# A change to a kernel

A Trainium2 kernel in raw Bass. Each change is traced through the code before it is run; then its result is given, and at the end why.

## The inputs

The reference program's inputs, by name, type and shape:

~~~text
x: float32 [8, 512, 512]
ctx_1024: float32 [8, 77, 512]
L0_xattn_Wq: float32 [512, 512]
L0_xattn_bq: float32 [512]
L0_xattn_Wk: float32 [512, 512]
L0_xattn_bk: float32 [512]
L0_xattn_Wv: float32 [512, 512]
L0_xattn_bv: float32 [512]
L0_xattn_Wo: float32 [512, 512]
L0_xattn_bo: float32 [512]
L0_ffn_ln1_weight: float32 [512]
L0_ffn_ln1_bias: float32 [512]
L0_ffn_ln2_weight: float32 [512]
L0_ffn_ln2_bias: float32 [512]
L0_ffn_qkv_weight: float32 [768, 512]
L0_ffn_proj_weight: float32 [512, 512]
L0_ffn_router_weight: float32 [512, 8]
L0_ffn_moe_w1: float32 [8, 512, 1024]
L0_ffn_moe_w2: float32 [8, 1024, 512]
~~~

## The kernel

This version passes the check below. Parts that the changes do not touch are left out, as marked.

~~~python
from contextlib import ExitStack
import concourse.bass as bass
from concourse import mybir
F32 = mybir.dt.float32
F32R = mybir.dt.float32r
I32 = mybir.dt.int32
F16 = mybir.dt.float16
ALU = mybir.AluOpType
ACT = mybir.ActivationFunctionType
X = mybir.AxisListType.X
P = 128
S = 8
L = 512
D = 512
KT = D // P
# ... lines 16 to 21 left out
NC = L // P
NT = S * NC
N = S * L
E = 8
# ... lines 26 to 29 left out
NBLK = E * BPE
GB = 2
GPE = BPE // GB
NG = E * GPE
EPS = 1e-5
SCALE = float(DH) ** -0.5
MASKED = -2.0 ** 100
TB = 32
FX = 7
# ... lines 39 to 45 stand in the diff
for _name, _n in SMALL_WIDTHS:
    SMALL_PLACES[_name] = (SMALL, _n)
    SMALL += _n
CONST_WIDTHS = (("ranks", E), ("number", NT), ("one", 1), ("ramp", P))
# ... lines 50 to 67 left out
def need(engine, sem, value):
    if not isinstance(value, int) or value > 0:
        engine.wait_ge(sem, value)
# ... lines 71 to 78 left out
def build(nc, a, out):
# ... lines 80 to 84 left out
    with whole:
# ... lines 86 to 88 left out
            def sb(name, shape, dt=F32):
                return stack.enter_context(nc.sbuf_tensor(name, shape, dt))
            return sb
        sb = keeper(whole)
        logits = sb("logits", [P, NT, E])
        tops = sb("tops", [P, NT, 8])
# ... lines 95 to 98 left out
        with lasting:
            weights = expert_weights(a, keeper(lasting), sem)
# ... lines 101 to 110 left out
        with main:
            build_main(nc, a, x2d, mid, out2d, z2d, small, logits, tops, choice, rows, weights, groups, keeper(main), sem)
        experts = ExitStack()
        with experts:
            build_experts(nc, out2d, z2d, small, rows, weights, groups, keeper(experts), sem)
LP = 4
FF = LP + 10
# ... lines 118 to 125 stand in the diff
def psum_jobs(i):
    tx, tq, tp, tw = tile(i, 1), tile(i, 2), tile(i, LP), tile(i, LP + 1)
    fz, fq, fs, fo, ft, fr = (tile(i, FF + n) for n in range(6))
    free = 1 if i < FF else 0
# ... lines 130 to 138 left out
def psum_plan():
# ... lines 140 to 147 left out
    for i in range(STEPS):
        if i == LATE:
            take(("place", 0, 0), [3])
            take(("table", 0, 0), [2])
        for kind, t, j, half in psum_jobs(i):
            if kind == "s":
                take((kind, t, j), [0, 1, 2, 3])
            else:
                take((kind, t, j), [4 * half + turn[half] % (2 if half == 0 and i >= LATE else 4)])
                turn[half] += 1
    return place, ousted
def build_main(nc, a, x2d, mid, out2d, z2d, small, logits, tops, choice, row_table, weights, groups, sb, sem):
    ident, ln1w, ln1b, ln2w, ln2b, bq, bk, mask, blocks = (
        small[n] for n in ("ident", "ln1w", "ln1b", "ln2w", "ln2b", "bq", "bk", "mask", "blocks"))
    wr = small["wr"].rearrange("p (k e) -> p k e", e=E)
    wq = [sb("wq_hi", [P, KT, D], F32R), sb("wq_lo", [P, KT, D], F32R)]
# ... lines 164 to 172 left out
    pT = sb("pT", [SK, 4, 4, P])
    oT = [sb("oT_hi", [P, KT, P], F32R), sb("oT_lo", [P, KT, P], F32R)]
    x2 = sb("x2", [P, 2, D])
    wqkv = [sb("wqkv_hi", [P, KT, QKV], F32R), sb("wqkv_lo", [P, KT, QKV], F32R)]
# ... lines 177 to 183 stand in the diff
    aT = [sb("aT_hi", [P, KT, P], F32R), sb("aT_lo", [P, KT, P], F32R)]
    shared_space = sb("ctx_then_block", [P, KT * S * SK + KT * D])
    def part(start, shape):
        size = 1
# ... lines 188 to 204 left out
    rk = h1[:, :, 0:D]
    rpj = h1[:, :, 0:D]
    rq = fx[:, 0:4, :]
    rqkv = fx[:, 0:6, :].rearrange("p a d -> p (a d)").rearrange("p (k n) -> p k n", k=KT)
# ... lines 209 to 220 stand in the diff
    with main_psum:
        ps = main_psum.enter_context(nc.psum_tensor("main_ps", [P, 8, 512], F32))
        small_in, wv_in, wq_in, wo_in, qkv_in, pj_in, bias_in, tok_in = (
            sem(n) for n in ("small_in", "wv_in", "wq_in", "wo_in", "qkv_in", "pj_in", "bias_in", "tok_in"))
# ... lines 225 to 227 left out
        fx_in = [sem(f"fx_in{n}") for n in range(FX)]
        x2_out = [sem(f"x2_out{n}") for n in range(2)]
        z2_out = [sem(f"z2_out{n}") for n in range(4)]
        base_out = [sem(f"base_out{n}") for n in range(FX)]
        names = ("tok_done key_mm key_done val_mm val_done wq_hi wq_lo wo_hi wo_lo piece_hi piece_lo "
                 "stat_x rstd_x normed_x xt_mm xt_hi xt_lo q_mm q_evac s_mm shifted exp_done rec_done shared pt_mm "
                 "pt_evac pv_mm o_hi o_lo wo_mm bias_x x2_done stat_f rstd_f shift_f z_done zt_mm y_done z_hi z_lo "
                 "qkv_mm q_turned k_turned v_kept v_spread s2_mm s2_sub exp2 rec2_done shared2 p2t_mm p2t_evac "
                 "o2_mm ao_done a_hi a_lo pj_mm h0_done h1_done stat_h rstd_h z2_done base_done z2t_mm y2_done "
                 "lg_mm lg_evac cleared dve_link pool_link "
                 "consts_done counted gap gap_exp weighed prefixed found blks act_rows hots tabled xg_cleared dist").split()
# ... lines 239 to 241 left out
        read_out = {
# ... lines 243 to 250 left out
            "lg": lambda t, j: (s["lg_evac"], t + 1), "wo": lambda t, j: (s["x2_done"], t + 1),
# ... lines 252 to 262 left out
        def link(engine, name, counter, instruction):
            counter[0] += 1
            instruction.then_inc(s[name], 1)
            engine.wait_ge(s[name], counter[0])
        def split_matmuls(pe, dst, lhs, rhs):
            for k in range(KT):
                for n, (l, r) in enumerate(PASSES):
                    last = pe.matmul(dst, lhs(l, k), rhs(r, k), start=k == 0 and n == 0,
# ... lines 271 to 281 left out
        def chosen(i, lag):
            for n, (at, first_tile, end) in enumerate(CHOICES):
                if at + lag == i:
                    return n, first_tile, end
            return None
# ... lines 287 to 289 left out
        def _(sp):
            def load_x(t):
                need(sp, s["xt_mm"], t - 2)
                sp.dma_start(xa[:, t % 3, :], x2d[row0(t):row0(t) + P, :]).then_inc(xa_in[t % 3], 16)
            for k in range(KT):
                sp.dma_start(cT[:, k, :], a["ctx_columns"][:, k, :]).then_inc(keys_in[k], 16)
                sp.dma_start(rk[:, k, :], a["wk_rows"][:, k, :]).then_inc(keys_in[k], 16)
                if k == 0:
                    load_x(0)
                    sp.dma_start(small["all"], a["small"]).then_inc(small_in, 16)
            load_x(1)
            sp.dma_start(rq, a["wq_rows"]).then_inc(wq_in, 16)
            sp.dma_start(rv, a["wv_rows"]).then_inc(wv_in, 16)
            sp.dma_start(ro, a["wo_rows"]).then_inc(wo_in, 16)
            sp.wait_ge(s["wq_lo"], 1)
            sp.dma_start(rqkv, a["qkv_rows"]).then_inc(qkv_in, 16)
            sp.wait_ge(s["key_mm"], 8)
            sp.dma_start(rpj, a["proj_rows"]).then_inc(pj_in, 16)
            for i in range(STEPS):
                if i + 2 < NT:
                    load_x(i + 2)
                t = tile(i, LP)
                if t is not None:
                    need(sp, s["x2_done"], t - 1)
                    sp.dma_start(xc[:, t % 2, :], x2d[row0(t):row0(t) + P, :]).then_inc(xc_in[t % 2], 16)
                f = tile(i, FF + 6)
                if f is not None:
                    sp.wait_ge(s["weighed"], f + 1)
                    for j in range(4):
                        sp.dma_start(block_rows(z2d, f, j), h1[TB * j:TB * (j + 1), f % 4, :])\
                          .then_inc(z2_out[f % 4], 16)
                f = tile(i, FF + 5)
                if f is not None:
                    sp.wait_ge(s["base_done"], f + 1)
                    for j in range(4):
                        sp.dma_start(block_rows(out2d, f, j), fx[TB * j:TB * (j + 1), f % FX, :])\
                          .then_inc(base_out[f % FX], 16)
                t = tile(i, LP + 1)
                if t is not None:
                    sp.wait_ge(s["x2_done"], t + 1)
                    sp.dma_start(mid[row0(t):row0(t) + P, :], x2[:, t % 2, :]).then_inc(x2_out[t % 2], 16)
                f = tile(i, FF - 2)
                if f is not None:
                    for n in range(2):
                        sp.wait_ge(x2_out[n], 16 * 4 * (f // 8 + 1))
                    sp.wait_ge(s["piece_lo"], 8)
                    need(sp, base_out[f % FX], 64 * (f // FX))
                    for j in range(4):
                        sp.dma_start(fx[TB * j:TB * (j + 1), f % FX, :], block_rows(mid, f, j))\
                          .then_inc(fx_in[f % FX], 16)
                if i == LATE - 1:
# ... lines 341 to 349 stand in the diff
                sp.wait_ge(z2_out[f % 4], 64 * (f // 4 + 1))
# ... lines 351 to 361 stand in the diff
                    for half in range(2):
                        pool.wait_ge(s["rec_done"], 2 * t + half + 1)
                        shares = pr[:, t % 2, 2 * half:2 * half + 2, :, :].rearrange("p b g k -> p (b g) k")
                        pool.tensor_tensor(shares, shares, bc(rec[:, t % 2, 8 * half:8 * half + 8], 2, [P, 8, SK]),
                                           ALU.mult).then_inc(s["shared"], 1)
# ... lines 367 to 380 stand in the diff
                f = tile(i, FF)
                if f is not None:
                    pool.wait_ge(s["z_hi"], f + 1)
                    need(pool, s["qkv_mm"], 2 * (f - 1))
                    pool.tensor_tensor(zT[f % 2][1][:, :, :], y, zT[f % 2][0][:, :, :].bitcast(F32), ALU.subtract)\
                        .then_inc(s["z_lo"], 1)
                f = tile(i, FF + 2)
                if f is not None:
# ... lines 389 to 392 left out
                    pool.tensor_tensor(vbd[:, :, :, :],
                                       bc(vn[:, f % 2, :].rearrange("p (g d) -> p g d", g=NKV), 2, shape),
                                       blocks.unsqueeze(1).unsqueeze(3).to_broadcast(shape), ALU.mult)\
                        .then_inc(s["v_spread"], 1)
                t = tile(i, LP)
                if t is not None:
                    pool.wait_ge(bias_in, 32)
                    pool.wait_ge(xc_in[t % 2], 16 * (t // 2 + 1))
                    pool.tensor_tensor(xc[:, t % 2, :], xc[:, t % 2, :], bo[:, :], ALU.add).then_inc(s["bias_x"], 1)
                f = tile(i, FF + 2)
                if f is not None:
                    pool.wait_ge(s["rec2_done"], f + 1)
                    pool.tensor_tensor(p2, p2, bc(rec2[:, f % 2, :], 2, [P, 16, TB]), ALU.mult)\
                        .then_inc(s["shared2"], 1)
                f = tile(i, FF + 5)
# ... lines 408 to 416 stand in the diff
                                            ALU.mult))
                    pool.tensor_scalar(h1[:, f % 4, D:ZW], same[:, :], share[:, 1:2], None, ALU.max)\
                        .then_inc(s["weighed"], 1)
                f = tile(i, FF - 1)
                if f is not None:
                    pool.wait_ge(s["stat_f"], f + 1)
# ... lines 423 to 432 stand in the diff
                if piece is not None:
                    n, raw, halves, _ = piece
                    pool.wait_ge(s["piece_hi"], n + 1)
                    pool.tensor_tensor(halves[1], raw, halves[0].bitcast(F32), ALU.subtract).then_inc(s["piece_lo"], 1)
                if i == 11:
                    pool.wait_ge(s["val_mm"], S)
                    pool.memset(kbd, 0.0).then_inc(s["cleared"], 1)
# ... lines 440 to 456 stand in the diff
                    act.wait_ge(s["xt_mm"], t + 1)
# ... lines 458 to 464 stand in the diff
                    act.wait_ge(wo_in, 16)
                    act.activation(wo[0][:, :, :], ro, ACT.Copy).then_inc(s["wo_hi"], 1)
                t = tile(i, LP)
                if t is not None:
                    for j in range(4):
                        act.wait_ge(s["pt_mm"], 4 * t + j + 1)
                        need(act, s["pv_mm"], t)
                        act.activation(pT[:, j, :, :],
                                       bank("pt", t, j)[0:SK, :].rearrange("p (g n) -> p g n", g=4),
                                       ACT.Copy).then_inc(s["pt_evac"], 1)
                f = tile(i, FF + 3)
                if f is not None:
                    act.wait_ge(s["p2t_mm"], f + 1)
                    need(act, s["o2_mm"], f)
                    act.activation(p2T, parts(bank("p2t", f)), ACT.Copy).then_inc(s["p2t_evac"], 1)
                f = tile(i, FF)
                if f is not None:
# ... lines 482 to 484 left out
                    for k in range(KT):
                        act.activation(y[:, k, :], bank("zt", f)[:, k * P:(k + 1) * P], ACT.Identity,
                                       bias=ln1b[:, k:k + 1], scale=ln1w[:, k:k + 1]).then_inc(s["y_done"], 1)
                    act.wait_ge(s["y_done"], 4 * f + 4)
                    need(act, s["qkv_mm"], 2 * (f - 1))
                    act.activation(zT[f % 2][0][:, :, :], y, ACT.Copy).then_inc(s["z_hi"], 1)
# ... lines 491 to 499 left out
                f = tile(i, FF + 3)
                if f is not None:
                    act.wait_ge(s["shift_f"], f + 1)
                    need(act, z2_out[f % 4], 64 * (f // 4))
                    need(act, s["z2t_mm"], f - 3)
                    need(act, s["piece_lo"], 8)
                    act.activation(h1[:, f % 4, 0:D], fx[:, f % FX, :], ACT.Identity, bias=shift[:, f % 8:f % 8 + 1],
                                   scale=rf[:, f % 8:f % 8 + 1]).then_inc(s["h0_done"], 1)
                f = tile(i, FF + 2)
                if f is not None:
                    act.wait_ge(s["s2_sub"], f + 1)
                    act.activation(p2, p2, ACT.Exp, scale=SCALE).then_inc(s["exp2"], 1)
                f = tile(i, FF + 3)
                if f is not None:
                    act.wait_ge(s["ao_done"], f + 1)
                    need(act, s["pj_mm"], f)
                    act.activation(aT[0][:, :, :], parts(ao), ACT.Copy).then_inc(s["a_hi"], 1)
                t = tile(i, 2)
                if t is not None:
                    for half in range(2):
                        act.wait_ge(s["shifted"], 2 * t + half + 1)
                        shares = pr[:, t % 2, 2 * half:2 * half + 2, :, :]
                        act.activation(shares, shares, ACT.Exp, scale=SCALE).then_inc(s["exp_done"], 1)
                f = tile(i, FF + 5)
                if f is not None:
                    act.wait_ge(s["lg_mm"], f + 1)
                    act.activation(logits[:, f, :], bank("lg", f)[:, 0:E], ACT.Copy).then_inc(s["lg_evac"], 1)
                f = tile(i, FF + 1)
                if f is not None:
                    act.wait_ge(s["qkv_mm"], 2 * f + 2)
                    need(act, s["v_spread"], f - 1)
                    act.activation(vn[:, f % 2, :], bank("qkv", f, 1)[:, P:2 * P], ACT.Copy).then_inc(s["v_kept"], 1)
                f = tile(i, FF + 5)
                if f is not None:
                    act.wait_ge(s["gap"], f + 1)
                    need(act, s["weighed"], f - 1)
                    act.activation(ex[:, f % 2:f % 2 + 1], gap[:, :], ACT.Exp).then_inc(s["gap_exp"], 1)
                f = tile(i, FF + 4)
                if f is not None:
                    act.wait_ge(s["z2t_mm"], f + 1)
                    need(act, s["lg_mm"], f)
                    for k in range(KT):
                        act.activation(y2[:, k, :], bank("z2t", f)[:, k * P:(k + 1) * P], ACT.Identity,
                                       bias=ln2b[:, k:k + 1], scale=ln2w[:, k:k + 1]).then_inc(s["y2_done"], 1)
                t = tile(i, LP)
                if t is not None:
                    act.wait_ge(s["pv_mm"], t + 1)
                    need(act, s["wo_mm"], t)
                    act.activation(oT[0][:, :, :], parts(bank("pv", t)), ACT.Copy).then_inc(s["o_hi"], 1)
                piece = weight_piece(i)
                if piece is not None:
                    n, raw, halves, arrived = piece
                    act.wait_ge(arrived, 16)
                    act.activation(halves[0], raw, ACT.Copy).then_inc(s["piece_hi"], 1)
                if i == LATE:
                    act.wait_ge(const_in, 32)
# ... lines 556 to 563 stand in the diff
                distance = choice["distance"][:, b % 2, :, :]
                need(act, s["act_rows"], b - 1)
                for n in range(BY_ACT):
                    t = part_no * BATCH + n
                    last = act.activation(distance[:, n, :], choice["ramp"], ACT.Abs, bias=choice["row"][:, k, t:t + 1],
                                          scale=-1.0)
# ... lines 570 to 572 left out
                act.activation(choice["hot_row"][:, b % 2, 0:BY_ACT, :], distance, ACT.Relu,
                               bias=choice["consts"][:, E + NT:E + NT + 1], scale=-1.0).then_inc(s["act_rows"], 1)
        @block.vector
        def _(dve):
            linked = [0]
            def chained(instruction):
                link(dve, "dve_link", linked, instruction)
            def stats(src, bn, mv):
                chained(dve.bn_stats(bn[:, :], src))
                return dve.bn_aggr(mv, bn[:, :])
            def stats_x(t):
                dve.wait_ge(xa_in[t % 3], 16 * (t // 3 + 1))
                stats(xa[:, t % 3, :], bnx, mvx[:, t % 2, :]).then_inc(s["stat_x"], 1)
            def norm_x(t):
                dve.wait_ge(s["rstd_x"], t + 1)
                dve.tensor_scalar(xa[:, t % 3, :], xa[:, t % 3, :], mvx[:, t % 2, 0:1], rx[:, t % 2:t % 2 + 1],
                                  ALU.subtract, ALU.mult).then_inc(s["normed_x"], 1)
            first, equal, hot, rest = (choice[n] for n in ("first", "equal", "hot", "rest"))
            number, ranks = (choice["consts"][:, start:start + n]
                             for start, n in (CONST_PLACES[c] for c in ("number", "ranks")))
            def choose(n, a, b):
                shape = [P, b - a, E]
                ranked = bc(ranks, 1, shape)
                some = equal[:, 0:b - a, :]
                dve.wait_ge(s["consts_done"], 1)
                for k in range(2):
                    src = (rest if k else logits)[:, a:b, :]
                    chained(dve.tensor_tensor(some, src, tops[:, a:b, k:k + 1].to_broadcast(shape), ALU.is_equal))
                    chained(dve.tensor_tensor(some, some, ranked, ALU.mult))
                    chained(dve.tensor_reduce(first[:, k, a:b], some, X, ALU.max))
                    chained(dve.tensor_tensor(hot[:, k, a:b, :], bc(first[:, k, a:b], 2, shape), ranked, ALU.is_equal))
                    if k == 0:
                        chained(dve.scalar_tensor_tensor(rest[:, a:b, :], hot[:, 0, a:b, :], HUGE, src, ALU.mult,
                                                         ALU.add))
                dve.tensor_tensor(choice["both"][:, a:b, :], hot[:, 0, a:b, :], hot[:, 1, a:b, :], ALU.add)\
                   .then_inc(s["counted"], 1)
            def last_tile(t):
                for k in range(2):
                    src = (rest if k else logits)[:, t, :]
                    chained(dve.scalar_tensor_tensor(equal[:, 0, :], src, tops[:, t, k:k + 1], ranks, ALU.is_equal,
                                                     ALU.mult))
                    chained(dve.tensor_reduce(first[:, k, t:t + 1], equal[:, 0, :], X, ALU.max))
                    chained(dve.tensor_scalar(hot[:, k, t, :], ranks, first[:, k, t:t + 1], None, ALU.is_equal))
                    if k == 0:
                        chained(dve.scalar_tensor_tensor(rest[:, t, :], hot[:, 0, t, :], HUGE, src, ALU.mult, ALU.add))
                dve.tensor_tensor(choice["both"][:, t, :], hot[:, 0, t, :], hot[:, 1, t, :], ALU.add)\
                   .then_inc(s["counted"], 1)
            def find_slots():
                within, wi, ri, row, blk, over, base, block_start = (
                    choice[c] for c in ("within", "wi", "ri", "row", "blk", "over", "base", "block_start"))
                product = choice["product"].rearrange("p (k t e) -> p k t e", k=2, t=NT)
                places = ps[:, place["place", 0, 0], 0:NT * E].rearrange("p (t e) -> p t e", e=E)
                chained(dve.tensor_scalar(base, first, -float(BPE), float(E * BPE), ALU.mult, ALU.add))
                dve.wait_ge(s["prefixed"], 1)
                chained(dve.tensor_tensor(product, hot, bc(places, 1, [P, 2, NT, E]), ALU.mult))
                chained(dve.tensor_reduce(within, product, X, ALU.add))
                dve.tensor_scalar(over, within, float(CAP), 1000.0, ALU.is_ge, ALU.mult)
                chained(dve.tensor_copy(wi, within))
                chained(dve.tensor_scalar(ri, wi, P - 1, None, ALU.bitwise_and))
                dve.tensor_tensor(base, base, over, ALU.add)
                dve.tensor_copy(row, ri).then_inc(s["found"], 1)
                dve.wait_ge(s["found"], 1)
                chained(dve.tensor_tensor(block_start, within, row, ALU.subtract))
                chained(dve.scalar_tensor_tensor(blk, block_start, 1.0 / P, base, ALU.mult, ALU.add))
            def one_hots():
                row, blk, ramp = (choice[c] for c in ("row", "blk", "ramp"))
                for b in range(2 * NT // BATCH):
                    k, part_no = divmod(b, NT // BATCH)
                    tiles = slice(part_no * BATCH, (part_no + 1) * BATCH)
                    rest_tiles = slice(part_no * BATCH + BY_ACT, (part_no + 1) * BATCH)
# ... lines 643 to 648 left out
                    shape_rows = [P, BATCH - BY_ACT, P]
                    dve.tensor_tensor(choice["hot_row"][:, b % 2, BY_ACT:BATCH, :], bc(ramp, 1, shape_rows),
                                      bc(row[:, k, rest_tiles], 2, shape_rows), ALU.is_equal)
                    dve.wait_ge(s["blks"], b + 1)
                    dve.tensor_tensor(hot_blk, is_blk, bc(number[:, tiles], 2, shape), ALU.mult).then_inc(s["hots"], 1)
            def write_rows():
                table = ps[:, place["table", 0, 0], 0:NBLK]
                empty, negative, token = (choice[c] for c in ("empty", "negative", "token"))
                dve.wait_ge(s["tabled"], 2 * NT // BATCH)
                dve.tensor_scalar(negative, table, 0.0, N / 2.0 - 1, ALU.is_lt, ALU.add)
                chained(dve.tensor_scalar(empty, table, 0.0, 2.0 * N - (N / 2.0 - 1), ALU.is_equal, ALU.mult))
                chained(dve.tensor_tensor(token, table, empty, ALU.add))
                chained(dve.tensor_tensor(token, token, negative, ALU.add))
                chained(dve.tensor_copy(row_table[:, :], token))
# ... lines 663 to 665 left out
            dve.wait_ge(s["wq_hi"], 1)
            dve.tensor_tensor(wq[1][:, :, :], rq, wq[0][:, :, :].bitcast(F32), ALU.subtract).then_inc(s["wq_lo"], 1)
            dve.wait_ge(small_in, 16)
            for n in range(8):
                m, h = divmod(n, 2)
                dve.wait_ge(s["key_mm"], n + 1)
                dve.tensor_scalar(kT[:, m, h * HC:(h + 1) * HC], ps[:, n, 0:HC], bk[:, m:m + 1], None,
                                  ALU.add).then_inc(s["key_done"], 1)
            def low_halves(i):
                t = tile(i, LP + 1)
                if t is not None:
                    dve.wait_ge(s["o_hi"], t + 1)
                    dve.tensor_tensor(oT[1][:, :, :], parts(bank("pv", t)), oT[0][:, :, :].bitcast(F32),
                                      ALU.subtract).then_inc(s["o_lo"], 1)
                t = tile(i, 1)
                if t is not None:
                    dve.wait_ge(s["xt_hi"], t + 1)
                    half = slice((t % 2) * P, (t % 2 + 1) * P)
                    dve.tensor_tensor(xT[1][:, :, half], parts(bank("xt", t)), xT[0][:, :, half].bitcast(F32),
                                      ALU.subtract).then_inc(s["xt_lo"], 1)
# ... lines 686 to 691 stand in the diff
                    dve.wait_ge(s["pj_mm"], f + 1)
                    dve.tensor_tensor(h1[:, f % 4, 0:D], bank("pj", f), h1[:, f % 4, 0:D], ALU.add)\
                       .then_inc(s["h1_done"], 1)
                    dve.wait_ge(s["h1_done"], f + 1)
                    stats(h1[:, f % 4, 0:D], bnh, mvh[:, f % 2, :]).then_inc(s["stat_h"], 1)
# ... lines 697 to 700 left out
                if t is not None:
# ... lines 702 to 705 left out
                    dve.tensor_tensor(x2[:, t % 2, :], bank("wo", t), xc[:, t % 2, :], ALU.add)\
# ... lines 707 to 710 left out
                f = tile(i, FF + 2)
                if f is not None:
# ... lines 713 to 715 left out
                    chained(dve.tensor_reduce(nm2[:, :], scores, X, ALU.max, negate=True))
                    dve.tensor_tensor(p2, scores, bc(nm2[:, :], 2, [P, 16, TB]), ALU.add).then_inc(s["s2_sub"], 1)
                f = tile(i, FF + 3)
# ... lines 719 to 723 left out
                if t is not None:
# ... lines 725 to 727 left out
                    if t < S:
                        m = mask.unsqueeze(1).unsqueeze(1).to_broadcast([P, 4, 4, SK])
                        chained(dve.tensor_tensor(scores, scores, m, ALU.add))
                    chained(dve.tensor_reduce(nm[:, :].rearrange("p (b g) -> p b g", b=4), scores, X, ALU.max,
                                              negate=True))
                f = tile(i, FF + 3)
                if f is not None:
                    dve.wait_ge(s["a_hi"], f + 1)
                    dve.tensor_tensor(aT[1][:, :, :], parts(ao), aT[0][:, :, :].bitcast(F32),
                                      ALU.subtract).then_inc(s["a_lo"], 1)
                if t is not None:
                    need(dve, s["pt_mm"], 4 * (t - 1))
                    for half in range(2):
                        dve.tensor_tensor(pr[:, t % 2, 2 * half:2 * half + 2, :, :],
                                          scores[:, 2 * half:2 * half + 2, :, :],
                                          bc(nm[:, 8 * half:8 * half + 8].rearrange("p (b g) -> p b g", b=2), 3,
                                             [P, 2, 4, SK]), ALU.add).then_inc(s["shifted"], 1)
                f = tile(i, FF + 4)
                if f is not None:
                    dve.wait_ge(s["rstd_h"], f + 1)
                    dve.wait_ge(s["base_done"], f + 1)
                    dve.tensor_scalar(h1[:, f % 4, 0:D], h1[:, f % 4, 0:D], mvh[:, f % 2, 0:1], rh[:, f % 2:f % 2 + 1],
                                      ALU.subtract, ALU.mult).then_inc(s["z2_done"], 1)
                f = tile(i, FF + 2)
                if f is not None:
                    dve.wait_ge(s["exp2"], f + 1)
# ... lines 754 to 765 stand in the diff
                    dve.wait_ge(bias_in, 32)
                    dve.tensor_tensor(va[:, t, :, :], bank("val", t)[0:SK, :].rearrange("p (h d) -> p h d", h=H),
                                      bv.rearrange("p (h d) -> p h d", h=H), ALU.add).then_inc(s["val_done"], 1)
                f = tile(i, FF + 1)
                if f is not None:
# ... lines 771 to 773 left out
                    dve.transpose(hq, parts(bank("qkv", f, 0))).then_inc(s["q_turned"], 1)
                    dve.wait_ge(s["v_kept"], f + 1)
                    for j in range(4):
                        rows = slice(TB * j, TB * (j + 1))
# ... lines 778 to 783 stand in the diff
                    need(dve, s["shift_f"], f - 1)
                    stats(fx[:, f % FX, :], bnf, mvf[:, f % 2, :]).then_inc(s["stat_f"], 1)
                if i < EARLY_LOW:
                    low_halves(i + 1)
                t = tile(i, 2)
                if t is not None:
                    need(dve, s["shared"], 2 * (t - 1))
                    for half in range(2):
# ... lines 792 to 794 left out
                        chained(dve.tensor_reduce(den[:, heads], shares, X, ALU.add))
                        dve.reciprocal(rec[:, t % 2, heads], den[:, heads]).then_inc(s["rec_done"], 1)
                f = tile(i, FF - 1)
                if f is not None:
                    dve.wait_ge(s["rstd_f"], f + 1)
                    dve.wait_ge(s["val_mm"], S)
# ... lines 801 to 809 stand in the diff
            write_rows()
        @block.tensor
        def _(pe):
            def transposes(kind, t, src):
# ... lines 814 to 817 left out
            def count_places(n, a, b):
                ahead, same_seq, lower_seq = (choice["orders"][:, m * P:(m + 1) * P] for m in range(3))
                places = ps[:, place["place", 0, 0], 0:NT * E].rearrange("p (t e) -> p t e", e=E)
# ... lines 821 to 823 left out
                for f in range(a, b):
                    both = choice["both"][:, f, :]
                    pe.matmul(places, lower_seq, bc(both, 1, [P, NT, E]), start=f == 0, stop=False)
                    if f + 1 < NT:
                        pe.matmul(places[:, f + 1:NT, :], same_seq, bc(both, 1, [P, NT - 1 - f, E]), start=False,
                                  stop=False)
                    last = pe.matmul(places[:, f, :], ahead, both, start=False, stop=f == NT - 1)
# ... lines 831 to 840 left out
            for i in range(STEPS):
                tx, tq, tp, tw = tile(i, 1), tile(i, 2), tile(i, LP), tile(i, LP + 1)
                fz, fq, fs, fo, ft, fr = (tile(i, FF + n) for n in range(6))
# ... lines 844 to 860 left out
                if i % 2 == 0 and tq is not None:
                    pe.wait_ge(s["xt_lo"], tq + 2)
                    pe.wait_ge(s["wq_lo"], 1)
                    for j in range(2):
                        bank_free(pe, "q", tq, j)
                        for m in range(2):
                            cols = slice((2 * j + m) * P, (2 * j + m + 1) * P)
                            last = split_matmuls(pe, bank("q", tq, j)[:, m * 256:(m + 1) * 256],
                                                 lambda h, k: wq[h][:, k, cols], lambda h, k: xT[h][:, k, :])
# ... lines 870 to 911 left out
                for k in range(KT):
# ... lines 913 to 918 left out
                    if fr is not None:
                        last = pe.matmul(bank("lg", fr)[:, 0:E], y2[:, k, :], wr[:, k, :], start=k == 0,
# ... lines 921 to 951 left out
                batch = chosen(i, 1)
                if batch is not None:
                    count_places(*batch)
            count_places(len(CHOICES) - 1, *CHOICES[-1][1:]).then_inc(s["prefixed"], 1)
            for old, t_old, j_old in ousted["table", 0, 0]:
                pe.wait_ge(*read_out[old](t_old, j_old))
            for b in range(2 * NT // BATCH):
                pe.wait_ge(s["hots"], b + 1)
                pe.wait_ge(s["act_rows"], b + 1)
                for n in range(BATCH):
                    last = pe.matmul(ps[:, place["table", 0, 0], 0:NBLK], choice["hot_row"][:, b % 2, n, :],
                                     choice["hot_blk"][:, b % 2, n, :], start=b == 0 and n == 0,
                                     stop=b == 2 * NT // BATCH - 1 and n == BATCH - 1)
                last.then_inc(s["tabled"], 1)
def routing_buffers(sb):
    buffers = {"consts": sb("consts", [P, CONSTS]), "orders": sb("orders", [P, 3 * P], F16),
# ... lines 968 to 974 stand in the diff
        buffers[name] = sb(name, [P, 2, NT])
    for name in ("wi", "ri"):
        buffers[name] = sb(name, [P, 2, NT], I32)
    return {name: buffer[tuple(slice(None) for _ in buffer.shape)] for name, buffer in buffers.items()}
CH = 8
# ... lines 980 to 985 left out
def expert_weights(a, sb, sem):
# ... lines 987 to 1003 left out
    def load(sp, e, c, p, j):
        n = At(c, CH * p + j, 2 * CH)
        need(sp, s["w_lo"], n.count(1, -1))
        if j < 4:
            sp.dma_start(raw[:, j % 2, :], a["L0_ffn_moe_w1"].rearrange("e (k p) f -> (e k) p f", p=P)
                         [bass.ds(e * KT + j, 1), :, :].rearrange("a p f -> (a p) f"))\
              .then_inc(raw_in[j % 2], 16)
        else:
            src = a["L0_ffn_moe_w2"].rearrange("e (q f p) n -> (e q) p f n", f=2, p=P)
            sp.dma_start(raw[:, j % 2, :].rearrange("p (f n) -> p f n", f=2),
                         src[bass.ds(e * 4 + (j - 4), 1), :, :, :].rearrange("a p f n -> (a p) f n"))\
              .then_inc(raw_in[j % 2], 16)
    def high(act, c, p, j):
        n = At(c, CH * p + j, 2 * CH)
        act.wait_ge(raw_in[j % 2], At(c, (CH * p + j) // 2, CH).count(16, 16))
        weights_free(act, c, p, j)
        act.activation(weight_piece(p, 0, j), raw[:, j % 2, :], ACT.Copy).then_inc(s["w_hi"], 1)
    def low(pool, c, p, j):
        n = At(c, CH * p + j, 2 * CH)
        pool.wait_ge(s["w_hi"], n.count(1, 1))
        weights_free(pool, c, p, j)
        pool.tensor_tensor(weight_piece(p, 1, j), raw[:, j % 2, :],
                           weight_piece(p, 0, j).bitcast(F32), ALU.subtract).then_inc(s["w_lo"], 1)
    return {"w1": w1, "w2": w2, "load": load, "high": high, "low": low, "counts": s}
def build_experts(nc, out2d, z2d, small, rows_table, weights, groups, sb, sem):
    ident, ln2w, ln2b = small["ident"], small["ln2w"], small["ln2b"]
    w1, w2, load, high, low = (weights[n] for n in ("w1", "w2", "load", "high", "low"))
# ... lines 1031 to 1039 left out
    with ExitStack() as st:
# ... lines 1041 to 1045 left out
        s = {**weights["counts"], **{n: sem("e_" + n) for n in names}}
# ... lines 1047 to 1061 left out
        def _(sp):
            for j in range(CH):
                load(sp, 1, 0, 1, j)
            with sp.Fori(1, E // 2) as c:
                for p in range(2):
                    for j in range(CH):
                        load(sp, c * 2 + p, c, p, j)
# ... lines 1069 to 1076 left out
        def split_pieces(c, i):
            p, g = divmod(i, GPE)
            if isinstance(c, int) and (c == E // 2 or (c == 0 and p == 0)):
# ... lines 1080 to 1083 left out
        def _(pool):
            def rows(g, k):
                return bass.IndirectOffsetOnAxis(ap=idx[:, g.s, k:k + 1], axis=0)
            def step(c, i):
# ... lines 1088 to 1096 left out
                for piece in split_pieces(c, i):
                    low(pool, *piece)
                g = At(c, i - 7, PER)
                if g.within(NG):
                    need_apart(pool, (s["summed"], g.count(GB, GB)))
                    for k in range(GB):
                        pool.indirect_dma_start(out=out2d[:, :], out_offset=rows(g, k), in_=og[:, k, :],
                                                in_offset=None, bounds_check=N - 1, oob_is_err=False,
                                                compute_op=ALU.add).then_inc(s["scattered"], 16)
# ... lines 1106 to 1108 left out
        def _(act):
            def step(c, i):
# ... lines 1111 to 1120 left out
                if g.within(NG):
                    for k in range(KT):
                        act.wait_ge(s["yk_done"], g.count(KT, k + 1))
                        need(act, s["fc1_mm"], g.count(4, -4))
                        act.activation(xT[g.s % 2][0][:, k, :], yk[:, k % 2, :], ACT.Copy).then_inc(s["xt_hi"], 1)
                for piece in split_pieces(c, i):
                    high(act, *piece)
            pipeline(act, step)
        @block.vector
        def _(dve):
            def step(c, i):
                g = At(c, i - 6, PER)
                if g.within(NG):
                    par = g.s % 2
                    for q in range(4):
# ... lines 1136 to 1138 left out
                        dve.tensor_tensor(o[1], gl[:, q % 2, :], o[0].bitcast(F32), ALU.subtract)\
                           .then_inc(s["h_lo"], 1)
                g = At(c, i - 4, PER)
                if g.within(NG):
                    dve.wait_ge(s["xt_mm"], g.count(1, 1))
                    dve.tensor_scalar(kept[:, g.s, :], xg[:, g.s % 2, :, expert_column(g)], 1.0, None, ALU.mult)\
                       .then_inc(s["share_kept"], 1)
                    for k in range(KT + 1):
                        if k < KT:
                            need(dve, s["xt_lo"], g.count(KT, k - 1))
                            dve.tensor_scalar(yk[:, k % 2, :].rearrange("p (b n) -> p b n", b=GB),
                                              pT[:, :, k * P:(k + 1) * P], ln2w[:, k:k + 1], ln2b[:, k:k + 1],
                                              ALU.mult, ALU.add).then_inc(s["yk_done"], 1)
                        if k > 0:
                            dve.wait_ge(s["xt_hi"], g.count(KT, k))
                            dve.tensor_tensor(xT[g.s % 2][1][:, k - 1, :], yk[:, (k - 1) % 2, :],
                                              xT[g.s % 2][0][:, k - 1, :].bitcast(F32), ALU.subtract).then_inc(s["xt_lo"], 1)
                g = At(c, i - 7, PER)
                if g.within(NG):
                    for k in range(GB):
# ... lines 1159 to 1161 left out
                        dve.tensor_scalar(og[:, k, :], pY[:, k, :], kept[:, g.s, k:k + 1], None, ALU.mult)\
# ... lines 1163 to 1167 left out
        def _(pe):
            def first_row(g):
                return pe.value_load(rows_table[0:1, bass.ds(table_col(g, 0), 1)], min_val=0, max_val=2 * N)
            def step(c, i):
                g = At(c, i - 6, PER)
                if g.within(NG):
                    row = first_row(g)
                    p = g.s // GPE
                    if g.s % GPE == 0:
                        pe.wait_ge(s["w_lo"], c * (2 * CH) + (CH * (g.off // GPE) + 4))
# ... lines 1178 to 1202 left out
                if g.within(NG):
# ... lines 1204 to 1206 left out
                    if g.s % GPE == 0:
                        pe.wait_ge(s["w_lo"], c * (2 * CH) + (CH * (g.off // GPE) + CH))
# ... lines 1209 to 1276 left out
~~~

## The check

Each version is built for the chip and then run in the instruction-level simulator with its race detector on. The run must end, and the outputs must be finite and agree with the reference within bounds. A version can fail by a data race, a semaphore race, a deadlock, NaN or inf, wrong values, a read of memory that it has not written, or a refusal by the build. The simulator fills memory that was never written with NaN and refuses most reads of bytes that still belong to an earlier tile.

## Change 1, to the kernel above

~~~diff
--- before.py
+++ after.py
@@ -39,7 +39,7 @@
 HUGE = -3e38
 ZW = D + E
 BATCH = 8
-BY_ACT = 6
+BY_ACT = 4
 SMALL_WIDTHS = (("bk", KT), ("bq", KT), ("ln1w", KT), ("ln1b", KT), ("ln2w", KT), ("ln2b", KT), ("wr", KT * E),
                 ("ident", P), ("mask", SK), ("blocks", 4))
 SMALL_PLACES, SMALL = {}, 0
@@ -118,8 +118,9 @@
 STEPS = NT + FF + 6
 EARLY_LOW = FF
 LATE = NT + LP + 2
-CHOICES = ((LATE, 0, 9), (LATE + 2, 9, 18), (LATE + 6, 18, 24), (LATE + 10, 24, 28), (STEPS - 2, 28, 31),
-           (STEPS, 31, 32))
+FIRST_PIECES = {LATE: (0,), LATE + 2: (1,), LATE + 4: (2,), LATE + 6: (3,), LATE + 8: (4,), LATE + 9: (5,),
+                LATE + 10: (6,), LATE + 11: (7,)}
+CHOICES = ((STEPS - 4, 0, 28), (STEPS - 2, 28, 31), (STEPS, 31, 32))
 PASSES = ((0, 0), (0, 1), (1, 0))
 def tile(i, lag):
     return i - lag if 0 <= i - lag < NT else None
@@ -177,7 +178,6 @@
     wpj = [sb("wpj_hi", [P, KT, D], F32R), sb("wpj_lo", [P, KT, D], F32R)]
     token_sel = sb("token_sel", [TB, P], F32R)
     token_mask = sb("token_mask", [TB, 16 * TB], F32R)
-    expo = sb("expo", [P, 1])
     fx = sb("fx", [P, FX, D])
     h1 = sb("h1", [P, 4, ZW])
     zT = [[sb(f"zT_{p}{h}", [P, KT, P], F32R) for h in range(2)] for p in range(2)]
@@ -209,12 +209,11 @@
     ro = pr[:, :, :, :, :].rearrange("p a b g k -> p (a b g k)")[:, 0:KT * D].rearrange("p (k n) -> p k n", k=KT)
     bnx, bnf, bnh = sb("bnx", [P, 6]), sb("bnf", [P, 6]), sb("bnh", [P, 6])
     mvx, mvf, mvh = sb("mvx", [P, 2, 2]), sb("mvf", [P, 2, 2]), sb("mvh", [P, 2, 2])
-    wx, wf, wh = sb("wx", [P, 1]), sb("wf", [P, 2]), sb("wh", [P, 1])
+    wf = sb("wf", [P, 1])
     rx, rf, rff, rh = sb("rx", [P, 2]), sb("rf", [P, 8]), sb("rff", [P, 2]), sb("rh", [P, 2])
     shift = sb("shift", [P, 8])
     gap, ex = sb("gap", [P, 1]), sb("ex", [P, 2])
-    share, share_sum, same = sb("share", [P, 2]), sb("share_sum", [P, 1]), sb("same", [P, E])
-    expo2 = sb("expo2", [P, 1])
+    share, same = sb("share", [P, 2]), sb("same", [P, E])
     nm, den, rec = sb("nm", [P, H]), sb("exp_sums", [P, H]), sb("rec", [P, 2, H])
     nm2, den2, rec2 = sb("nm2", [P, 16]), sb("exp_sums2", [P, 16]), sb("rec2", [P, 2, 16])
     main_psum = ExitStack()
@@ -341,9 +340,9 @@
                     sp.wait_ge(s["x2_done"], NT)
                     sp.dma_start(choice["consts"], a["routing_consts"]).then_inc(const_in, 16)
                     sp.dma_start(choice["product"][:, 0:3 * P], a["routing_orders"]).then_inc(const_in, 16)
-                if 0 <= i - LATE < CH:
+                for j in FIRST_PIECES.get(i, ()):
                     sp.wait_ge(s["x2_done"], NT)
-                    weights["load"](sp, 0, 0, 0, i - LATE)
+                    weights["load"](sp, 0, 0, 0, j)
             for f in range(NT - FX, NT):
                 sp.wait_ge(base_out[f % FX], 64 * (f // FX + 1))
             for f in range(NT - 4, NT):
@@ -351,11 +350,8 @@
         @block.gpsimd
         def _(pool):
             linked = [0]
-            def power(dst, var, work):
-                link(pool, "pool_link", linked, pool.tensor_scalar(work, var, EPS, None, ALU.add))
-                return pool.tensor_tensor(dst, work, expo[:, 0:1], ALU.pow)
-            link(pool, "pool_link", linked, pool.memset(expo[:, :], -0.5))
-            link(pool, "pool_link", linked, pool.memset(expo2[:, :], -1.0))
+            def power(dst, var):
+                return pool.tensor_scalar(dst, var, EPS, -0.5, ALU.add, ALU.pow)
             for i in range(STEPS):
                 t = tile(i, LP - 1)
                 if t is not None:
@@ -367,14 +363,14 @@
                 f = tile(i, FF + 4)
                 if f is not None:
                     pool.wait_ge(s["stat_h"], f + 1)
-                    power(rh[:, f % 2:f % 2 + 1], mvh[:, f % 2, 1:2], wh[:, :]).then_inc(s["rstd_h"], 1)
+                    power(rh[:, f % 2:f % 2 + 1], mvh[:, f % 2, 1:2]).then_inc(s["rstd_h"], 1)
                     pool.tensor_tensor(fx[:, f % FX, :], fx[:, f % FX, :], h1[:, f % 4, 0:D], ALU.add)\
                         .then_inc(s["base_done"], 1)
                 t = tile(i, 0)
                 if t is not None:
                     pool.wait_ge(s["stat_x"], t + 1)
-                    power(rx[:, t % 2:t % 2 + 1], mvx[:, t % 2, 1:2], wx[:, :]).then_inc(s["rstd_x"], 1)
-                if i == 2:
+                    power(rx[:, t % 2:t % 2 + 1], mvx[:, t % 2, 1:2]).then_inc(s["rstd_x"], 1)
+                if i == 3:
                     pool.wait_ge(s["wo_hi"], 1)
                     pool.tensor_tensor(wo[1][:, :, :], ro, wo[0][:, :, :].bitcast(F32), ALU.subtract)\
                         .then_inc(s["wo_lo"], 1)
@@ -408,9 +404,8 @@
                 if f is not None:
                     pool.wait_ge(s["gap_exp"], f + 1)
                     later = ex[:, f % 2:f % 2 + 1]
-                    link(pool, "pool_link", linked, pool.tensor_scalar(share_sum[:, :], later, 1.0, None, ALU.add))
                     link(pool, "pool_link", linked,
-                         pool.tensor_tensor(share[:, 0:1], share_sum[:, :], expo2[:, :], ALU.pow))
+                         pool.tensor_scalar(share[:, 0:1], later, 1.0, -1.0, ALU.add, ALU.pow))
                     pool.tensor_tensor(share[:, 1:2], later, share[:, 0:1], ALU.mult)
                     link(pool, "pool_link", linked,
                          pool.tensor_scalar(same[:, :], logits[:, f, :], tops[:, f, 0:1], share[:, 0:1], ALU.is_equal,
@@ -423,10 +418,10 @@
                     var = mvf[:, f % 2, 1:2]
                     link(pool, "pool_link", linked,
                          pool.tensor_scalar(wf[:, 0:1], var, 1.0 + EPS, EPS * EPS, ALU.mult, ALU.add))
-                    pool.tensor_tensor(rff[:, f % 2:f % 2 + 1], wf[:, 0:1], expo[:, 0:1], ALU.pow)\
+                    pool.tensor_scalar(rff[:, f % 2:f % 2 + 1], wf[:, 0:1], 0.0, -0.5, ALU.add, ALU.pow)\
                         .then_inc(s["rstd_f"], 1)
                     need(pool, s["h0_done"], f - 7)
-                    link(pool, "pool_link", linked, power(rf[:, f % 8:f % 8 + 1], var, wf[:, 1:2]))
+                    link(pool, "pool_link", linked, power(rf[:, f % 8:f % 8 + 1], var))
                     pool.tensor_scalar(shift[:, f % 8:f % 8 + 1], mvf[:, f % 2, 0:1], rf[:, f % 8:f % 8 + 1], -1.0,
                                        ALU.mult, ALU.mult).then_inc(s["shift_f"], 1)
                 piece = weight_piece(i)
@@ -440,17 +435,17 @@
                 if i == LATE:
                     pool.wait_ge(s["x2_done"], NT)
                     pool.memset(groups["xg"][:, :, :, :], 0.0).then_inc(s["xg_cleared"], 1)
-                if 0 <= i - LATE - 1 < CH:
-                    weights["low"](pool, 0, 0, i - LATE - 1)
+                for j in FIRST_PIECES.get(i - 1, ()):
+                    weights["low"](pool, 0, 0, j)
             pool.wait_ge(s["xg_cleared"], 1)
         @block.scalar
         def _(act):
+            act.wait_ge(wq_in, 16)
+            act.activation(wq[0][:, :, :], rq, ACT.Copy).then_inc(s["wq_hi"], 1)
             act.dma_start(x2[0:TB, 0, 0:P], a["token_sel"]).then_inc(tok_in, 16)
             act.dma_start(x2[0:TB, 1, :], a["token_mask"]).then_inc(tok_in, 16)
             act.dma_start(bv, a["L0_xattn_bv"].partition_broadcast(SK)).then_inc(bias_in, 16)
             act.dma_start(bo[:, :], a["L0_xattn_bo"].partition_broadcast(P)).then_inc(bias_in, 16)
-            act.wait_ge(wq_in, 16)
-            act.activation(wq[0][:, :, :], rq, ACT.Copy).then_inc(s["wq_hi"], 1)
             for i in range(STEPS):
                 t = tile(i, 1)
                 if t is not None:
@@ -458,7 +453,7 @@
                     need(act, s["q_mm"], 2 * (t // 2))
                     act.activation(xT[0][:, :, (t % 2) * P:(t % 2 + 1) * P], parts(bank("xt", t)), ACT.Copy)\
                         .then_inc(s["xt_hi"], 1)
-                if i == 1:
+                if i == 2:
                     act.wait_ge(tok_in, 32)
                     act.activation(token_sel[:, :], x2[0:TB, 0, 0:P], ACT.Copy)
                     act.activation(token_mask[:, :], x2[0:TB, 1, :], ACT.Copy).then_inc(s["tok_done"], 1)
@@ -556,8 +551,8 @@
                     act.activation(choice["orders"], choice["product"][:, 0:3 * P], ACT.Copy)
                     act.activation(choice["ramp"], choice["consts"][:, CONSTS - P:CONSTS], ACT.Copy)\
                         .then_inc(s["consts_done"], 1)
-                if 0 <= i - LATE - 1 < CH:
-                    weights["high"](act, 0, 0, i - LATE - 1)
+                for j in FIRST_PIECES.get(i - 1, ()):
+                    weights["high"](act, 0, 0, j)
             act.wait_ge(s["found"], 1)
             for b in range(2 * NT // BATCH):
                 k, part_no = divmod(b, NT // BATCH)
@@ -686,6 +681,9 @@
             for i in range(STEPS):
                 if i == 0 or i > EARLY_LOW:
                     low_halves(i)
+                batch = chosen(i, 0)
+                if batch is not None:
+                    choose(*batch)
                 f = tile(i, FF + 4)
                 if f is not None:
                     dve.wait_ge(s["h0_done"], f + 1)
@@ -754,12 +752,6 @@
                     need(dve, s["shared2"], f - 1)
                     chained(dve.tensor_reduce(den2[:, :], p2, X, ALU.add))
                     dve.reciprocal(rec2[:, f % 2, :], den2[:, :]).then_inc(s["rec2_done"], 1)
-                f = tile(i, FF + 5)
-                if f is not None:
-                    dve.wait_ge(s["lg_evac"], f + 1)
-                    chained(dve.max(tops[:, f, :], logits[:, f, :]))
-                    need(dve, s["gap_exp"], f)
-                    dve.tensor_tensor(gap[:, :], tops[:, f, 1:2], tops[:, f, 0:1], ALU.subtract).then_inc(s["gap"], 1)
                 t = tile(i, 2)
                 if t is not None and t < S:
                     dve.wait_ge(s["val_mm"], t + 1)
@@ -778,6 +770,12 @@
                         k_turn = dve.transpose(kbd[rows, :, j, :],
                                                bank("qkv", f, 1)[rows, 0:P].rearrange("p (g d) -> p g d", g=NKV))
                     k_turn.then_inc(s["k_turned"], 1)
+                f = tile(i, FF + 5)
+                if f is not None:
+                    dve.wait_ge(s["lg_evac"], f + 1)
+                    chained(dve.max(tops[:, f, :], logits[:, f, :]))
+                    need(dve, s["gap_exp"], f)
+                    dve.tensor_tensor(gap[:, :], tops[:, f, 1:2], tops[:, f, 0:1], ALU.subtract).then_inc(s["gap"], 1)
                 f = tile(i, FF - 1)
                 if f is not None:
                     dve.wait_ge(fx_in[f % FX], 64 * (f // FX + 1))
@@ -801,9 +799,6 @@
                     need(dve, s["zt_mm"], f)
                     dve.tensor_scalar(z, fx[:, f % FX, :], mvf[:, f % 2, 0:1], rff[:, f % 2:f % 2 + 1],
                                       ALU.subtract, ALU.mult).then_inc(s["z_done"], 1)
-                batch = chosen(i, 0)
-                if batch is not None:
-                    choose(*batch)
             last_tile(CHOICES[-1][1])
             find_slots()
             one_hots()
@@ -968,7 +963,7 @@
                "ramp": sb("ramp", [P, P], F16), "both": sb("both", [P, NT, E], F16),
                "distance": sb("distance", [P, 2, BY_ACT, P], F16), "hot_row": sb("hot_row", [P, 2, BATCH, P], F16),
                "is_blk": sb("is_blk", [P, 2, BATCH, NBLK], F16), "hot_blk": sb("hot_blk", [P, 2, BATCH, NBLK], F16),
-               "equal": sb("equal", [P, 9, E]), "hot": sb("hot", [P, 2, NT, E]), "rest": sb("rest", [P, NT, E]),
+               "equal": sb("equal", [P, NT, E]), "hot": sb("hot", [P, 2, NT, E]), "rest": sb("rest", [P, NT, E]),
                "product": sb("product", [P, 2 * NT * E]), "empty": sb("empty", [P, NBLK]),
                "negative": sb("negative", [P, NBLK]), "token": sb("token", [P, NBLK])}
     for name in ("first", "within", "row", "blk", "over", "base", "block_start"):
~~~

### Trace

1. Hunks in order:
 - `BY_ACT` 6 to 4: it sizes `distance` and the split of `hot_row`.
 - `CHOICES` becomes three entries, and `FIRST_PIECES` spreads the eight expert loads.
 - `expo`, `expo2`, `wx`, `wh` and `share_sum` go; `wf` shrinks to one column.
 - The SP load loop uses `FIRST_PIECES`.
 - `power` becomes one `tensor_scalar(add, pow)` on Pool, as do the share and `rff`.
 - The Pool `wo_lo` block moves from `i == 2` to `i == 3`.
 - Pool `low` and ACT `high` use `FIRST_PIECES.get(i - 1)`.
 - On ACT, `wq_hi` precedes four DMA starts, and the token copies move from step 1 to step 2.
 - On DVE, `choose` moves to near the start of the step, and the `tops`/`gap` block moves after `k_turned`.
 - `equal` grows from 9 to NT tiles.

2. Constants. NT = 8 * 4 = 32, FF = 14, STEPS = 52, LATE = 38.

3. `BY_ACT`. ACT writes `hot_row[:, b % 2, 0:4]` from `distance` of 4 rows. DVE writes 4:8 through `BY_ACT:BATCH`, and `rest_tiles` starts at `part_no * 8 + 4`. All eight rows are written, and PE waits for both `hots` and `act_rows`. The split is consistent.

4. `CHOICES`. At step 48, are tops 0..27 written before `choose(0, 0, 28)`? The tops tile at step i is i - 19, so step 47 wrote tile 28. At step 50, tiles 28..30 are needed and step 49 wrote 30. `last_tile(31)` runs after the loop, and step 50 wrote 31. `chained(dve.max(...))` completes each one. `equal[:, 0:28, :]` fits NT. PE counts at steps 49 and 51 and after the loop. This closes.

5. Load pieces. Load j needs `w_lo` at j - 1. Load 5 at step 47 needs 4, and piece 3 is lowered at step 45. Load 6 at 48 needs 5, and piece 4 is lowered at 47. Load 7 at 49 needs 6, and piece 5 is lowered at 48. `low` of piece 7 falls at step 50, below 52. No cycle and no lost piece.

6. Pool `pow`. `tensor_scalar(dst, var, EPS, -0.5, ALU.add, ALU.pow)` gives (var + eps)^-0.5, as before. Two-op `tensor_scalar` already runs on Pool, and `pow` already runs there in `tensor_tensor`. The operands are SBUF. `rf` is still linked before `shift` reads it, and `share[:, 0:1]` is linked before its two readers. `wf[:, 0:1]` is rewritten only after the linked `rf` op behind its reader. No printed line still reads a removed name.

7. Moved `gap` block. DVE now waits `v_kept` before it issues `gap`. Could ACT need `gap` before `v_kept`? ACT's order is `lg_evac`, `v_kept`, then `act.wait_ge(s["gap"], f + 1)`. Pool waits `gap_exp` after its `shared2` work, whose `rec2_done` DVE issues earlier in the step. No cycle there.

8. ACT start. `wq_hi` waits only for `wq_in`, which SP issues without waiting on the bias or token transfers. Delaying those DMAs makes no loop in the printed lines. The token staging sits in `x2`, whose first DVE write is of tile 0; the waits at lines 702 to 705 are left out.

9. The `wo_lo` block. It reads `ro`, and `ro = pr[...].rearrange(...)[:, 0:KT*D]`, the first 2048 floats of `pr`. Tile 0's scores occupy `pr[:, 0]`, the first 16 * SK floats of the same buffer. So `pr` may not be written for tile 0 until Pool has read `ro`.

10. Pool by hand, new version.
 - Step 0: `stat_x` 1, `rstd_x`. Steps 1 and 2: the same for tiles 1 and 2, with no `wo_lo` now.
 - Step 3: `t = tile(3, LP - 1)` = 0, so the first instructions are `pool.wait_ge(s["rec_done"], 1)`, a multiply in place on `pr[:, 0, 0:2]`, `pool.wait_ge(s["rec_done"], 2)`, and a multiply on `pr[:, 0, 2:4]`.
 - Only then comes `rstd_x` for tile 3, and then `if i == 3:` with the read of `ro` and `.then_inc(s["wo_lo"], 1)`.
 Before the change, the read at step 2 preceded all of this.

11. Who makes `rec_done` reach 1? DVE, under `t = tile(i, 2)`, after ACT's exponential of tile 0, which waits `s["shifted"]` at 1. DVE's `shifted` op writes `pr[:, 0, 0:2]` over the bytes of `ro`. So the increment of `wo_lo` follows `rec_done`, which follows `exp_done`, which follows DVE's write of `pr`.

12. Is DVE's write held for `wo_lo`? The printed wait, `need(dve, s["pt_mm"], 4 * (t - 1))`, emits nothing at t = 0. Lines 725 to 727 are left out, so an explicit wait is not visible. The passing version must still order Pool's `ro` read before DVE's write, since the race detector is on. The sole increment that ends that read is `wo_lo`. Any later Pool increment in the old code lies in step 3 behind `rec_done`, itself downstream of DVE's write, so it cannot serve. Hence some wait on `wo_lo`, direct or through another engine, precedes DVE's first `shifted`. The diff touches no such wait.

13. The cycle is then: Pool at step 3 waits `rec_done` >= 1 with `wo_lo` = 0. `rec_done` needs `exp_done`, which needs `shifted`. DVE's `shifted` needs `wo_lo` >= 1. Pool is in order and cannot reach the increment. No timing breaks this, because every edge is program order or a semaphore wait. Were the wait absent, `ro` would be read after Pool itself had multiplied over it, and `wo` low would be wrong. No reading of the hidden lines leaves the move harmless.

14. Weighing. Choices, pieces, `pow`, `gap` and the one-hot split close. The move of `wo_lo` behind the `rec_done` wait of tile 0 is certain on every schedule and is met around step 2 or 3, before any output. The forecast is a hang, with Pool on `rec_done` and the scores path on `wo_lo`; a race or wrong values is the lesser alternative.

Verdict before the run: it deadlocks (chance of passing: 3 in 100).

### Result

The version was refused by the build.

~~~text
AssertionError: tensor_scalar on nc.gpsimd: op0=add and op1=pow must each be one of bypass, add, subtract, mult, max, min, is_equal, is_gt, is_ge, is_le, is_lt, the Pool engine's TENSOR_SCALAR op set (neuron-cc: NCC_IXCG966 "Instruction engine check failed (Pool)"; a bit-vector op pair is a Vector-engine-only form there, NCC_IBIR766). not_equal and the bit-vector ops run on nc.vector.tensor_scalar; divide, pow, mod and abs_max on neither engine's tensor_scalar
  line 112, in build: build_main(nc, a, x2d, mid, out2d, z2d, small, logits, tops, choice, rows, weights, groups, keeper(main), sem)
  line 350, in build_main: @block.gpsimd
  line 372, in _: power(rx[:, t % 2:t % 2 + 1], mvx[:, t % 2, 1:2]).then_inc(s["rstd_x"], 1)
  line 354, in power: return pool.tensor_scalar(dst, var, EPS, -0.5, ALU.add, ALU.pow)
~~~

## Trying a fix

The message says that Pool's `tensor_scalar` has no `pow`. Line 354, `pool.tensor_scalar(dst, var, EPS, -0.5, ALU.add, ALU.pow)`, is reached from line 372, the `rx` call, where the build stops. The change set this off by fusing the old `tensor_tensor` power. The same slip stands in `share[:, 0:1]` and in `rff`. A repair can supply the exponents -0.5 and -1.0 as [P, 1] tiles and use `tensor_tensor`, which the passing version ran on Pool. The sum can stay in the destination, with a link before the power, so `wx`, `wh` and `share_sum` stay removed. The DVE form is no way out, since the message bars `pow` there too. Separately, steps 11 to 13 find the `wo_lo` cycle behind `rec_done`; that block needs step 2 again.

~~~diff
--- before.py
+++ after.py
@@ -211,4 +211,5 @@
     mvx, mvf, mvh = sb("mvx", [P, 2, 2]), sb("mvf", [P, 2, 2]), sb("mvh", [P, 2, 2])
     wf = sb("wf", [P, 1])
+    expo, expo2 = sb("expo", [P, 1]), sb("expo2", [P, 1])
     rx, rf, rff, rh = sb("rx", [P, 2]), sb("rf", [P, 8]), sb("rff", [P, 2]), sb("rh", [P, 2])
     shift = sb("shift", [P, 8])
@@ -352,5 +353,8 @@
             linked = [0]
             def power(dst, var):
-                return pool.tensor_scalar(dst, var, EPS, -0.5, ALU.add, ALU.pow)
+                link(pool, "pool_link", linked, pool.tensor_scalar(dst, var, EPS, None, ALU.add))
+                return pool.tensor_tensor(dst, dst, expo[:, 0:1], ALU.pow)
+            link(pool, "pool_link", linked, pool.memset(expo[:, :], -0.5))
+            link(pool, "pool_link", linked, pool.memset(expo2[:, :], -1.0))
             for i in range(STEPS):
                 t = tile(i, LP - 1)
@@ -371,5 +375,5 @@
                     pool.wait_ge(s["stat_x"], t + 1)
                     power(rx[:, t % 2:t % 2 + 1], mvx[:, t % 2, 1:2]).then_inc(s["rstd_x"], 1)
-                if i == 3:
+                if i == 2:
                     pool.wait_ge(s["wo_hi"], 1)
                     pool.tensor_tensor(wo[1][:, :, :], ro, wo[0][:, :, :].bitcast(F32), ALU.subtract)\
@@ -406,5 +410,7 @@
                     later = ex[:, f % 2:f % 2 + 1]
                     link(pool, "pool_link", linked,
-                         pool.tensor_scalar(share[:, 0:1], later, 1.0, -1.0, ALU.add, ALU.pow))
+                         pool.tensor_scalar(share[:, 0:1], later, 1.0, None, ALU.add))
+                    link(pool, "pool_link", linked,
+                         pool.tensor_tensor(share[:, 0:1], share[:, 0:1], expo2[:, :], ALU.pow))
                     pool.tensor_tensor(share[:, 1:2], later, share[:, 0:1], ALU.mult)
                     link(pool, "pool_link", linked,
@@ -419,5 +425,5 @@
                     link(pool, "pool_link", linked,
                          pool.tensor_scalar(wf[:, 0:1], var, 1.0 + EPS, EPS * EPS, ALU.mult, ALU.add))
-                    pool.tensor_scalar(rff[:, f % 2:f % 2 + 1], wf[:, 0:1], 0.0, -0.5, ALU.add, ALU.pow)\
+                    pool.tensor_tensor(rff[:, f % 2:f % 2 + 1], wf[:, 0:1], expo[:, 0:1], ALU.pow)\
                         .then_inc(s["rstd_f"], 1)
                     need(pool, s["h0_done"], f - 7)
~~~

No printed Pool `tensor_scalar` keeps `pow`, and each in-place sum is linked before its power reads it. ACT now makes `wo_hi` in step 2, ahead of its wait for `shifted`, so Pool's step 2 can raise `wo_lo` before `rec_done` is needed. `equal` adds 736 bytes per partition while `distance` gives back 1024, so space should hold. The remaining risk is a left-out wait touched by the moved `choose`, `gap` or ACT blocks; passing is likelier than not. Chance of passing: 77 in 100.

The patched version passed the check.

The run confirms that the patched build accepts Pool's `pow` in `tensor_tensor`, and the check passes; the patched version was not run on a chip. The patch cures the fault. It gives up the fused forms in `power`, `share[:, 0:1]` and `rff` and the move to `i == 3`, but keeps the `FIRST_PIECES`, `CHOICES` and `gap` changes.

The first try says of `wo_lo`, "that block needs step 2 again". That rests on a wait inferred from left-out lines, and no run tested that hunk alone. On the printed order, `wo_lo` only has to come before Pool's wait for `rec_done`, so the top of step 3 would also break such a cycle.

## Why change 1 failed

The deciding rule is that legality goes by instruction form and engine, not by op alone. It comes from the build's message, which lists what a Pool `tensor_scalar` may take. Before the change these lines were protected by splitting the work: `tensor_scalar` did only the addition (for `rff`, a multiply and an add into `wf`), and `tensor_tensor` did the power with `expo` or `expo2` as its second operand.

On a chip. The build refuses this version, so no program exists and nothing reaches a chip.

The trace in hindsight. Step 6 went wrong. It said "Two-op `tensor_scalar` already runs on Pool, and `pow` already runs there in `tensor_tensor`", and joined the two facts as if legality were per op and not per instruction form. The printed kernel gave the warning. It kept `expo` and `expo2` as memory operands for two constants, with an added `link` for each sum. Its printed Pool `tensor_scalar` calls used only `add`, `mult`, `is_equal` and `max`.

Step 14 ranked a hang as met first, but a refusal comes while instructions are still being built.

The move of `wo_lo` to `i == 3` never ran. It puts the increment behind the `rec_done` wait of tile 0, and `ro` does share bytes with `pr`. The wait that would close the cycle is inferred in step 12, so a hang is likely but not shown. Step 13 states the edge "DVE's `shifted` needs `wo_lo` >= 1" as a fact, and step 14 calls the outcome "certain on every schedule"; both rest on the wait inferred in step 12. Step 12 places any later Pool increment in step 3: the `piece_lo` increment comes after the `wo_lo` block within a step, and `weight_piece` is left out, so the printed lines alone do not show that none falls at step 2. The patched version has `if i == 2:` again, so its pass does not show what the move would have done.

To carry over. When a change folds a `tensor_tensor` with a constant tile into a `tensor_scalar`, check each op, first and second, against the op set of that instruction on that engine; its use in another instruction form proves nothing. Check this before any semaphore order, since a refusal by the build comes first.
